# A change to a kernel

A Trainium2 kernel in raw Bass. Each change is traced through the code before it is run; then its result is given, and at the end why.

## The inputs

From the reference program:

~~~python
kernel_name = 'mk_decoder_postln_d4_seqx_r4_2b7e84'
~~~

The reference program's inputs, by name, type and shape:

~~~text
x: float32 [4, 512, 512]
ctx_512: float32 [4, 512, 128]
L0_attn_slope_rate: float32 [16, 1, 1]
L0_attn_W_qkvu: float32 [2048, 512]
L0_attn_W_out: float32 [512, 512]
L0_ffn_gate_w: float32 [512, 8]
L0_ffn_up_w: float32 [512, 2048]
L0_ffn_down_w: float32 [2048, 512]
L0_ffn_expert_weight: float32 [512, 512]
L0_ffn_ln_gamma: float32 [512]
L0_ffn_ln_beta: float32 [512]
L1_attn_qkv_w: float32 [16, 48]
L1_attn_conv_w0: float32 [8, 1, 3, 3]
L1_attn_conv_b0: float32 [8]
L1_attn_conv_w1: float32 [8, 1, 3, 3]
L1_attn_conv_b1: float32 [8]
L1_attn_proj_w: float32 [16, 16]
L1_attn_proj_b: float32 [16]
L1_attn_ln_w: float32 [16]
L1_attn_ln_b: float32 [16]
L1_xattn_Wq: float32 [128, 128]
L1_xattn_Wk: float32 [128, 128]
L1_xattn_gamma_raw: float32 []
L1_ffn_w_gate: float32 [2048, 512]
L1_ffn_w_up: float32 [2048, 512]
L1_ffn_w_down: float32 [512, 2048]
L2_attn_WQ_w: float32 [512, 512]
L2_attn_WQ_b: float32 [512]
L2_attn_WK_w: float32 [512, 512]
L2_attn_WK_b: float32 [512]
L2_attn_WV_w: float32 [512, 512]
L2_attn_WV_b: float32 [512]
L2_attn_WO_w: float32 [512, 512]
L2_attn_WO_b: float32 [512]
L2_xattn_Wq: float32 [512, 512]
L2_xattn_Wkv_expand: float32 [1024, 128]
L2_xattn_Wout: float32 [512, 512]
L2_ffn_gate_weight: float32 [64, 512]
L2_ffn_w_gate: float32 [64, 512, 192]
L2_ffn_w_up: float32 [64, 512, 192]
L2_ffn_w_down: float32 [64, 192, 512]
L3_attn_Wq: float32 [512, 512]
L3_attn_bq: float32 [512]
L3_attn_Wk: float32 [512, 512]
L3_attn_bk: float32 [512]
L3_attn_Wv: float32 [512, 512]
L3_attn_bv: float32 [512]
L3_attn_Wc: float32 [512, 512]
L3_attn_bc: float32 [512]
L3_xattn_W_k: float32 [128, 128]
L3_xattn_b_k: float32 [128]
L3_xattn_ln_gamma: float32 [512]
L3_xattn_ln_beta: float32 [512]
L3_ffn_w1: float32 [2048, 512]
L3_ffn_b1: float32 [2048]
L3_ffn_w2: float32 [512, 2048]
L3_ffn_b2: float32 [512]
~~~

## The kernel

This version passes the check below. Parts that the changes do not touch are left out, as marked.

~~~python
import numpy as np
import concourse.bass as bass
from concourse import mybir
F32 = mybir.dt.float32
BF16 = mybir.dt.bfloat16
F32R = mybir.dt.float32r
U32 = mybir.dt.uint32
I32 = mybir.dt.int32
ALU = mybir.AluOpType
ACT = mybir.ActivationFunctionType
AX = mybir.AxisListType
P = 128
NT = 16
# ... lines 14 to 17 left out
NE = 64
# ... lines 19 to 21 left out
class Engine:
# ... lines 23 to 28 left out
    def done(self, *key):
        self.n += 1
        for kk in ((), key):
            self.counted[self.name, self.stage, kk] = self.n
        return self.sems[self.stage], 1
# ... lines 34 to 38 left out
    def wait_ge(self, other, *key, stage=None):
        if key and type(key[-1]) is int and key[-1] < 0:
            return
        at = other.value(key, stage or other.stage)
        if at is None:
            assert not key or self.counted.get("first"), (self.name, other.name, key, stage)
            return
        sem, n = at
        if self.met.get(sem.name, 0) < n:
            self.met[sem.name] = n
            self.queue.wait_ge(sem, n)
# ... lines 50 to 55 left out
class Transfers:
# ... lines 57 to 59 left out
    def value(self, key, stage):
        at = self.counted.get(("dma", stage, key))
        return at and (self.sems[at[0]], at[1])
    def start(self, by, out, in_, *key, **kw):
        i, turn = self.n % len(self.sems), self.n // len(self.sems)
        self.n += 1
        if turn:
            if by.met.get(self.sems[i].name, 0) < 16 * turn:
                by.met[self.sems[i].name] = 16 * turn
                by.queue.wait_ge(self.sems[i], 16 * turn)
        by.queue.dma_start(out, in_, **kw).then_inc(self.sems[i], 16)
        self.counted["dma", self.stage, key] = i, 16 * turn + 16
class Banks:
    def __init__(self, k, aps):
        self.k, self.aps, self.n, self.by, self.at = k, aps, 0, [()] * len(aps), {}
    def take(self, *key, by):
        i = self.n % len(self.aps)
        self.n += 1
        for engine, *what in self.by[i]:
            self.k.pe.wait_ge(engine, *what)
        self.by[i], self.at[key] = by, i
        return self.aps[i]
    def of(self, *key):
        return self.aps[self.at[key]]
# ... lines 84 to 89 left out
def quad(ap):
    return ap.rearrange("p (k n) -> p k n", k=4)
def rows(ap):
    return ap.rearrange("(k p) n -> p k n", p=P)
class K:
    def __init__(self, nc, ins, out, counted):
        self.nc, self.ins, self.out = nc, ins, out
# ... lines 97 to 100 left out
        self.sp = Engine(nc, "sp", nc.sync, counted)
        self.dma = Transfers(nc, 24, counted)
        self.W = 51800
        self.arena_at = (nc.sbuf_base + 31) // 32 * 32
        self.arena = nc.alloc_sbuf_tensor("arena", [P, self.W], F32)
        self.ps = nc.alloc_psum_tensor("ps", [P, 8, 512], F32)
        self.off = 0
        self.nr = 0
        self.stages = []
    def alloc(self, shape, dt=F32):
        n = int(np.prod(shape))
        words = (n + 1) // 2 if dt == BF16 else n
        o = self.off = (self.off + 7) // 8 * 8
        self.off += words
        assert self.off <= self.W, f"sbuf {self.off}"
        return self.view(o, shape, dt)
# ... lines 117 to 122 left out
    def view(self, o, shape, dt=F32):
        n = int(np.prod(shape))
        a = self.arena[:, o:o + (n if dt != BF16 else n // 2)]
        return self.shaped(a.bitcast(dt) if dt != F32 else a, shape)
# ... lines 127 to 134 left out
    def bank(self, i, n=1):
# ... lines 136 to 153 left out
        self.dma.stage = label
        self.stages.append(label)
    def mm(self, out, lhsT, rhs, start, stop):
        return self.nc.tensor.matmul(out, lhsT, rhs, start=start, stop=stop, skip_group_check=True)
    def tr(self, out, in_):
        ident = self.idb if in_.dtype == BF16 else self.idf
        n = in_.shape[0]
        return self.nc.tensor.transpose(out, in_, ident[0:n, 0:n])
    def start(self):
        nc, dma, sp, dve, pool = self.nc, self.dma, self.sp, self.dve, self.pool
        self.X = self.alloc([NT, D])
        self.idf = self.alloc([P])
        self.idb = self.alloc([P], BF16)
        self.mq = self.alloc([P], BF16)
        self.mk = self.alloc([P], BF16)
        self.nhalf = self.alloc([32])
        self.st = self.alloc([4, 8])
        self.mv = self.alloc([4, 4])
        self.zb = [self.alloc([D]) for _ in range(4)]
        self.thr = self.alloc([NT])
        self.bsc = self.alloc([8])
        self.mex, self.mrow = self.alloc([2, 3]), self.alloc([2])
        self.base = self.off
        for e in (self.pe, self.act, dve, pool):
            e.begin("start")
        dma.stage = "start"
        self.stages.append("start")
        tmp = self.view(self.base, [3, P])
        dma.start(sp, self.idf, self.ins["c_ident"], "ident")
        dma.start(sp, tmp, self.ins["c_masks"], "masks")
        self.load_x(0)
        dve.wait_ge(dma, "masks")
        nc.vector.tensor_copy(self.idb, tmp[:, 0, :]).then_inc(*dve.done("idb"))
        nc.vector.tensor_copy(self.mq, tmp[:, 1, :]).then_inc(*dve.done("mq"))
        nc.vector.tensor_copy(self.mk, tmp[:, 2, :]).then_inc(*dve.done("mk"))
        nc.gpsimd.memset(self.nhalf, -0.5).then_inc(*pool.done("nhalf"))
# ... lines 190 to 197 left out
    def norm_rstd(self, i):
        nc, dve, pool, n = self.nc, self.dve, self.pool, i % 4
        pool.wait_ge(dve, "var", i)
        nc.gpsimd.tensor_scalar(self.mv[:, n, 2:3], self.mv[:, n, 1:2], 1e-5, 1.0, ALU.add, ALU.mult).then_inc(
            *pool.done("vareps", i))
        pool.wait_ge(pool, "vareps", i)
        nc.gpsimd.tensor_tensor(self.mv[:, n, 3:4], self.mv[:, n, 2:3], self.nhalf[:, 0:1], ALU.pow).then_inc(
            *pool.done("rstd", i))
# ... lines 206 to 210 left out
    def norm(self, i, last=NT - 1):
        self.norm_stats(i)
        if i:
            self.norm_x(i - 1)
        if i == last:
            self.norm_x(i)
# ... lines 217 to 231 left out
    pe, act, dve, dma = k.pe, k.act, k.dve, k.dma
# ... lines 233 to 280 left out
                nc.vector.tensor_copy(k.thr[:, n:n + 1], k.tm8[:, 0:1]).then_inc(*dve.done("thr", n))
            yield
def advance(part, steps):
    for _ in range(steps):
# ... lines 285 to 291 left out
    sp, dve, dma = k.sp, k.dve, k.dma
# ... lines 293 to 317 left out
    nc, dve, dma = k.nc, k.dve, k.dma
# ... lines 319 to 347 left out
def l0_attn(k):
    nc, ins, pe, act, dve, pool, sp, dma = k.nc, k.ins, k.pe, k.act, k.dve, k.pool, k.sp, k.dma
    k.stage("l0attn")
    k.off = k.base
    WQ, WO = k.alloc([4, 2048]), k.alloc([4, 512])
# ... lines 353 to 355 left out
    R, S4, OB = k.banks(0, 3), k.banks(3, 4), k.banks(7, 1)
# ... lines 357 to 368 left out
    LAGS = (0, 1, 2, 3, 4)
# ... lines 370 to 581 left out
def l0_xattn(k):
    nc, ins, pe, act, dve, pool, sp, dma = k.nc, k.ins, k.pe, k.act, k.dve, k.pool, k.sp, k.dma
    k.stage("l0xattn")
    k.off = k.base
# ... lines 586 to 604 left out
        for t4 in range(4):
# ... lines 606 to 649 left out
    def tensor():
        for what, i, j in order():
            b = i // 4
            if what == "prep2":
                bb = S1.take("kt", i, j, by=((act, "ks", i, j),))[:, 0, :].bitcast(BF16).rearrange("p (h n) -> p h n", n=P)
# ... lines 655 to 658 left out
            elif what == "qt":
                s1 = S1.take("qt", i, j, by=((act, "q", i, 2 * j + 1),))
                pe.wait_ge(pool, "qparts", i)
                for u in range(2):
                    bb = s1[:, u, :].bitcast(BF16).rearrange("p (h n) -> p h n", n=P)
# ... lines 664 to 674 left out
            elif what == "maxrows":
                bb = S1.take("mr", i, by=((dve, "mr", i),))[:, 0, 0:64].bitcast(BF16)
                pe.wait_ge(dve, "ms", i)
                k.tr(bb[0:96, :], ms).then_inc(*pe.done("mr", i))
            elif what == "second":
                v, t4 = tile(j)
                bb = S2.take("s2", i, j, by=((act, "p", i, j),))
# ... lines 682 to 696 left out
            elif what == "back":
                bb = quad(S1.take("ott", i, j, by=((dve, "oa", i, j),))[:, 0, :])
# ... lines 699 to 702 left out
    def scalar():
        for what, i, j in order():
            if what == "prep2":
# ... lines 706 to 708 left out
                bb = S1.of("kt", i, j)[:, 0, :].bitcast(BF16).rearrange("p (h n) -> p h n", n=P)
                act.wait_ge(pool, "kst0")
                nc.scalar.activation(KS[i % 2][:, :, j * P:j * P + P], bb, ACT.Copy).then_inc(*act.done("ks", i, j))
            elif what == "qt":
                s1 = S1.of("qt", i, j)
                for u in range(2):
# ... lines 715 to 717 left out
                    bb = s1[:, u, :].bitcast(BF16).rearrange("p (h n) -> p h n", n=P)
# ... lines 719 to 735 left out
        for what, i, j in order():
# ... lines 737 to 785 left out
        for what, i, j in order():
# ... lines 787 to 821 left out
def l0_ffn(k):
    nc, ins, pe, act, dve, pool, sp, dma = k.nc, k.ins, k.pe, k.act, k.dve, k.pool, k.sp, k.dma
    k.stage("l0ffn")
    k.off = k.base
# ... lines 826 to 836 left out
    YB, H, R = k.banks(0, 4).aps, k.banks(4, 2), k.banks(6, 2)
    k.ring = R
    def order():
        for t4 in range(4):
# ... lines 841 to 877 left out
        for what, n in order():
# ... lines 879 to 915 left out
    def scalar():
        for what, n in order():
# ... lines 918 to 932 left out
            elif what == "gate":
                act.wait_ge(pe, "e", n)
                act.wait_ge(dve, "scale", n)
                act.wait_ge(dve, "y", n - 4)
                nc.scalar.activation(ES[n % 4], R.of("e", n), ACT.Copy, scale=sm[:, n, 8:9]).then_inc(*act.done("e", n))
    def vector():
        for what, n in order():
            if what == "finish":
# ... lines 941 to 945 left out
                nc.vector.bn_stats(sm[:, n, 9:15], YS[n % 3]).then_inc(*dve.done("ybn", n))
                dve.wait_ge(dve, "ybn", n)
                nc.vector.bn_aggr(sm[:, n, 16:18], sm[:, n, 9:15]).then_inc(*dve.done("yvar", n))
# ... lines 949 to 952 left out
            elif what == "finish2":
# ... lines 954 to 956 left out
                nc.vector.scalar_tensor_tensor(out=k.zb[n % 4], in0=YS[n % 3], scalar=sm[:, n, 19:20], in1=XG[n % 4], op0=ALU.mult,
                                               op1=ALU.add).then_inc(*dve.done("z", n))
                k.norm(n)
            elif what == "ticks":
                advance(k.thr_parts[2], n)
            elif what == "gate":
# ... lines 963 to 965 left out
                nc.vector.tensor_tensor(sm[:, n, 8:9], sm[:, n, 0:1], sm[:, n, 1:2], ALU.add).then_inc(*dve.done("scale", n))
    def gpsimd():
        for what, n in order():
            if what == "finish":
# ... lines 970 to 973 left out
                nc.gpsimd.tensor_tensor(sm[:, n, 19:20], sm[:, n, 18:19], k.nhalf[:, 0:1], ALU.pow).then_inc(*pool.done("yrstd", n))
            elif what == "finish2":
                k.norm_rstd(n)
# ... lines 977 to 983 left out
    vector()
    gpsimd()
def l1_attn(k):
# ... lines 987 to 993 stand in the diff
    BD, BP, CW, LB, PM = k.l1_consts
    BV, BR, BL, ONE = k.alloc([3, 64]), k.alloc([64]), k.alloc([512]), k.alloc([P])
    mark = k.off
# ... lines 997 to 999 left out
    SG, AA = [k.alloc([8 - OWN, 8, 8]) for _ in range(2)], [k.alloc([8, 8, 8]) for _ in range(2)]
    A2 = [k.alloc([8, 16, 8]) for _ in range(2)]
    LE = [k.alloc([8, 8, 8]) for _ in range(3)]
# ... lines 1003 to 1012 stand in the diff
    QP = [k.bank(6 + j)[:, 0, 0:64 * OWN].rearrange("p (w i c) -> p w i c", w=OWN, i=8) for j in range(2)]
    BD1 = BD[:, 1, 192:256].rearrange("p (x c) -> p x c", c=8)
# ... lines 1015 to 1021 stand in the diff
            if n < NJ:
                yield "qk", n
            if n >= 2:
                yield "lepe", n - 2
            if 1 <= n <= NJ:
                yield "av", n - 1
            if n < NJ:
                yield "soft", n
            if n + 1 < NJ:
# ... lines 1031 to 1033 left out
            if 1 <= n <= NJ:
                yield "over", n - 1
    def group(sset, il):
        return 4 * (il % 4) + 2 * sset + il // 4
    def a2(n):
        return n if n < 8 else 8 + (n - 8) // 2
    def wait_a2(engine, n):
        c = a2(n) - 2
# ... lines 1042 to 1057 stand in the diff
        for i in range(NT):
            pe.wait_ge(dve, "x", i, stage="l0ffn")
            r = early.take("xt", i, by=((act, "xt", i),))
            for c in range(4):
# ... lines 1062 to 1066 left out
        for what, n in order():
            if what == "front" and n < 8:
                for t2 in range(2):
                    for c2 in range(2):
                        r = R.take("q", n, t2, c2, by=((act, "l", n, t2, c2),))
                        for c in range(2):
                            l = XT[:, 2 * c2 + c, (2 * n + t2) * P:(2 * n + t2) * P + P]
                            k.mm(r[:, 256 * c:256 * c + 256], l, BD[:, 0, :], True, False)
                            t = k.mm(r[:, 256 * c + 192:256 * c + 256], ONE[0:1], BR[0:1], False, True)
                        t.then_inc(*pe.done("q", n, t2, c2))
            elif what == "front":
                sset, c = (n - 8) // 4, (n - 8) % 4
                def col(il):
                    return XT[:, c, group(sset, il) * P:group(sset, il) * P + P]
                r = R.take("l", n, by=((act, "le", n),))
                k.mm(r, ONE[0:1], BL[0:1], True, False)
# ... lines 1083 to 1091 left out
            elif what == "back" and n < 8:
                pe.wait_ge(pool, "a2", n)
                for t2 in range(2):
                    r = R.take("bt", n, t2, by=((act, "yt", n, t2),))
                    for h in range(2):
                        c = 256 * t2 + 128 * h
                        t = k.tr(r[:, h * P:h * P + P], A2[a2(n) % 2].rearrange("p a b c -> p (a b c)")[:, c:c + 128])
                    t.then_inc(*pe.done("bt", n, t2))
            elif what == "back" and n % 2:
                pe.wait_ge(pool, "a2", n)
                for q4 in range(2):
                    r = R.take("bt", n, q4, by=((act, "yt", n, q4),))
                    for j in range(4):
                        t = k.tr(r[:, j * P:j * P + P], A2[a2(n) % 2][:, 4 * q4 + j].rearrange("p w c -> p (w c)"))
                    t.then_inc(*pe.done("bt", n, q4))
        pe.wait_ge(act, "yt", NJ - 1, 1)
        pe.wait_ge(dve, "attn", NJ - 1)
        pe.wait_ge(dve, "centred weights")
        for s, rl in skew(16, LAGS):
            if s == 0:
# ... lines 1112 to 1122 stand in the diff
    def scalar():
        for i in range(NT):
            act.wait_ge(pe, "xt", i)
            col = 256 * (i // 8) + 64 * (i // 4 % 2) + 16 * (i % 4)
# ... lines 1127 to 1131 left out
        for what, n in order():
            if what == "front":
# ... lines 1134 to 1136 left out
                act.wait_ge(pool, "a2", n - 3)
# ... lines 1138 to 1140 left out
                if n < 8:
                    for t2 in range(2):
                        for c2 in range(2):
                            act.wait_ge(pe, "q", n, t2, c2)
                            w = slice(4 * t2 + 2 * c2, 4 * t2 + 2 * c2 + 2)
# ... lines 1146 to 1169 left out
            elif what == "soft":
                act.wait_ge(dve, "centred", n)
                act.wait_ge(pool, "av", n - 2)
                nc.scalar.activation(SP[n % 2], SP[n % 2], ACT.Exp, scale=SCL).then_inc(*act.done("exp", n))
                act.wait_ge(act, "exp", n)
                nc.scalar.activation(SG[n % 2], SP[n % 2][:, OWN:8], ACT.Copy).then_inc(*act.done("e", n))
            elif what == "back" and n < 8:
                for t2 in range(2):
                    act.wait_ge(pe, "bt", n, t2)
                    nc.scalar.activation(YT1[:, :, (2 * n + t2) * P:(2 * n + t2) * P + P],
                                         R.of("bt", n, t2)[:, 0:256].rearrange("p (h n) -> p h n", h=2), ACT.Copy).then_inc(
                        *act.done("yt", n, t2))
            elif what == "back" and n % 2:
                sset, half = (n - 8) // 4, (n - 8) // 2 % 2
                for q4 in range(2):
                    gi = group(sset, 4 * q4) * P
                    act.wait_ge(pe, "bt", n, q4)
                    nc.scalar.activation(YT2[:, half, :].rearrange("p (l n) -> p l n", l=4)[:, :, gi:gi + P],
                                         quad(R.of("bt", n, q4)), ACT.Copy).then_inc(*act.done("yt", n, q4))
        for s, rl in skew(16, LAGS):
            if s == 0:
                act.wait_ge(pe, "r", rl)
                act.wait_ge(dve, "yss", rl - 4)
                nc.scalar.activation(Z[rl % 4], RB.of("r", rl)[:, 0, :], ACT.Square).then_inc(*act.done("ysq", rl))
# ... lines 1194 to 1197 left out
    def vector():
# ... lines 1199 to 1202 left out
        for br, b in enumerate((BR, BL)):
            b = b.rearrange("p (x c) -> p x c", c=8)
            nc.vector.tensor_copy(b, CW[:, br, 3].unsqueeze(1).to_broadcast(list(b.shape))).then_inc(*dve.done())
# ... lines 1206 to 1219 left out
        for w, name in ((BP.rearrange("p b (x c) -> p (b x) c", c=16), "weights"), (LB[:, 0, :].rearrange("p (x c) -> p x c", c=16), "bias")):
            mean = mz[0].rearrange("p a b -> p (a b)")[:, 0:32]
            dve.settle()
            nc.vector.tensor_reduce(mean, w, AX.X, ALU.add).then_inc(*dve.done())
            dve.settle()
            nc.vector.tensor_scalar(mean, mean, 1.0 / 16, None, ALU.mult).then_inc(*dve.done())
            dve.settle()
            nc.vector.tensor_tensor(w, w, mean.unsqueeze(2).to_broadcast([P, 32, 16]), ALU.subtract).then_inc(
                *dve.done("centred " + name))
        dve.also("centred weights")
        for what, n in order():
# ... lines 1231 to 1237 left out
            elif what == "soft":
# ... lines 1239 to 1242 left out
                dve.wait_ge(dve, "attn", n - 2)
# ... lines 1244 to 1255 left out
            elif what == "over":
# ... lines 1257 to 1264 left out
                dve.wait_ge(dve, "attn", n - 1)
                nc.vector.tensor_reduce(AP, PR[n % 2].rearrange("p (s c) -> p s c", c=8), AX.X, ALU.add).then_inc(*dve.done("asum", n))
                dve.wait_ge(dve, "asum", n)
                dve.wait_ge(pool, "a2", n - 2)
                nc.vector.tensor_tensor(AA[n % 2].rearrange("p w i c -> p (w i) c"), aa, r.unsqueeze(2).to_broadcast([P, 64, 8]), ALU.mult
                                        ).then_inc(*dve.done("attn", n))
        for e in (act, dve, pool, pe):
            dve.wait_ge(e, *{"act": ("yt", NJ - 1, 1), "dve": ("attn", NJ - 1), "pool": ("a2", NJ - 1), "pe": ("bt", NJ - 1, 1)}[e.name])
        for s, rl in skew(16, LAGS):
            y, z, m = Y[rl % 4], Z[rl % 4], sm[rl % 4]
# ... lines 1275 to 1281 left out
            elif s == 2:
# ... lines 1283 to 1293 left out
                dve.wait_ge(dve, "tn", rl - 4)
                nc.vector.tensor_tensor(y3, RB.of("r", rl)[:, 0, :].rearrange("p (x c) -> p x c", c=16),
                                        m[:, 3, :].unsqueeze(2).to_broadcast([P, 32, 16]), ALU.mult).then_inc(*dve.done("yn", rl))
            elif s == 3:
# ... lines 1298 to 1310 stand in the diff
        nc.gpsimd.memset(ONE, 1.0).then_inc(*pool.done("one"))
        for what, n in order():
            if what == "qk":
                pool.wait_ge(act, "l", n)
# ... lines 1315 to 1326 left out
            elif what == "lepe":
                pool.wait_ge(dve, "attn", n)
                wait_a2(pool, n)
                le, aa, o = LE[n % 3], AA[n % 2], A2[a2(n) % 2]
                if n < 8:
                    o = o.rearrange("p a b c -> p (a b c)")[:, 0:512].rearrange("p (w i c) -> p w i c", w=8, i=8)
                    nc.gpsimd.tensor_tensor(o, le, aa, ALU.add).then_inc(*pool.done("a2", n))
                else:
                    nc.gpsimd.tensor_tensor(o[:, :, 8 * (n % 2):8 * (n % 2) + 8, :], le.rearrange("p w i c -> p i w c"),
                                            aa.rearrange("p w i c -> p i w c"), ALU.add).then_inc(*pool.done("a2", n))
        for s, rl in skew(16, LAGS):
            y = Y[rl % 4]
            if s == 2:
                pool.wait_ge(dve, "yn", rl)
# ... lines 1341 to 1348 stand in the diff
    vector()
    gpsimd()
def bit_weights(k):
    k.WG, k.WU, k.WD = k.alloc([4, 2048], BF16), k.alloc([4, 2048], BF16), k.alloc([16, 512], BF16)
    k.HM = k.alloc([P])
    k.bitoff = k.off
def l1_xattn(k):
# ... lines 1356 to 1406 stand in the diff
                for j in range(2):
                    act.wait_ge(pe, "qk", i, j)
                    if i >= 2:
                        act.wait_ge(pe, "s", 4 * (i - 2) + 3)
                    nc.scalar.activation(QK[i % 2][j], R.of("qk", i, j), ACT.Copy, scale=SIM if j == 0 else 1.0).then_inc(
# ... lines 1412 to 1426 stand in the diff
        dve.settle()
        nc.vector.reciprocal(gr[:, 1:2], gr[:, 1:2]).then_inc(*dve.done())
        dve.settle()
        nc.vector.tensor_scalar(gr[:, 2:3], gr[:, 1:2], -1.0, 2.0, ALU.mult, ALU.add).then_inc(*dve.done("mixed"))
        nc.vector.tensor_scalar(gr[:, 3:4], gr[:, 1:2], 0.5, None, ALU.mult).then_inc(*dve.done("half"))
        for what, i in order():
            if what == "learned":
# ... lines 1434 to 1458 stand in the diff
    vector()
    gpsimd()
def moe_place(k):
# ... lines 1462 to 1464 left out
def l1_ffn(k):
    nc, ins, pe, act, dve, pool, sp, dma = k.nc, k.ins, k.pe, k.act, k.dve, k.pool, k.sp, k.dma
    k.stage("l1ffn")
    k.off = k.bitoff
    R = k.banks(0, 8)
# ... lines 1470 to 1474 left out
    HA, HB = ([k.alloc([2048]) for _ in range(2)] for _ in range(2))
# ... lines 1476 to 1482 left out
    early = k.W - 4104
    assert k.off <= early
    k.early2 = [k.view(early + 2048 * j, [4, 512]) for j in range(2)]
    sc = k.bsc
    HN = float(1.0 / np.sqrt(2048))
    LAG = dict(quant=0, turn=1, up=2, up2=2, hadamard=3, stats=4, scale=4, clip=4, down=5)
# ... lines 1489 to 1495 left out
    def butterfly(f, i, lv, op):
        src, dst = (HA, HB) if lv % 2 == 0 else (HB, HA)
# ... lines 1498 to 1500 left out
    def tensor():
        for what, i in order("hadamard down up turn"):
            if what == "turn":
                bb = eighths(R.take("xt", i, by=((act, "xt", i),)))
# ... lines 1505 to 1516 left out
            elif what == "hadamard":
                pe.wait_ge(dve, "u", i, 3)
                for c in range(4):
                    bb = quad(R.take("it", i, c, by=((act, "it", i, c),)))
# ... lines 1521 to 1529 left out
            elif what == "down":
                pe.wait_ge(act, "yb", i)
                for c in range(2):
                    bb = eighths(R.take("yt", i, c, by=((act, "yt", i, c),)))
                    for j in range(8):
                        t = k.tr(bb[:, j, :], YB[i % 2][:, (8 * c + j) * P:(8 * c + j + 1) * P])
                    t.then_inc(*pe.done("yt", i, c))
                r = R.take("y", i, by=((dve, "z", i),))
                for j in range(16):
                    pe.wait_ge(act, "yt", i, j // 8)
                    t = k.mm(r, YT[i % 2][:, j, :], k.WD[:, j, :], j == 0, j == 15)
                t.then_inc(*pe.done("y", i))
    def scalar():
        for what, i in order("hadamard scale down up clip up2 turn quant"):
# ... lines 1544 to 1548 left out
            elif what in ("up", "up2"):
                for c in (0, 1) if what == "up" else (2, 3):
# ... lines 1551 to 1554 left out
                    nc.scalar.activation(SG[n % 3], R.of("g", i, c), ACT.Silu, scale=sm[:, i, 2:3]).then_inc(*act.done("g", i, c))
# ... lines 1556 to 1586 left out
        for what, i in order("quant stats hadamard clip down up"):
# ... lines 1588 to 1645 left out
        for what, i in order("hadamard down"):
            if what == "hadamard":
                pool.wait_ge(dve, "b1", i)
                butterfly(nc.gpsimd.tensor_tensor, i, 2, ALU.add).then_inc(*pool.done("b2", i))
                butterfly(nc.gpsimd.tensor_tensor, i, 2, ALU.subtract).then_inc(*pool.done("b2", i))
# ... lines 1651 to 1677 left out
    sp, dve, dma = k.sp, k.dve, k.dma
# ... lines 1679 to 1700 left out
    nc, dve, dma = k.nc, k.dve, k.dma
# ... lines 1702 to 1730 left out
def route_place(k, spare, pairs, wide, big):
    at = [0] * len(spare)
# ... lines 1733 to 1753 left out
    pe, act, dve, dma = k.pe, k.act, k.dve, k.dma
# ... lines 1755 to 1797 left out
def route_dve(k, what, i, ring):
    nc, pe, act, dve, pool, dma = k.nc, k.pe, k.act, k.dve, k.pool, k.dma
    j = i % 2
    ee, mm, rw, sc, t8, s8 = k.rEE[j], k.rMM[j], k.rRW[j], k.rSC[j], k.rT8[j], k.rS8[j]
# ... lines 1802 to 1842 left out
        nc.vector.tensor_scalar(k.rIX[j].bitcast(U32), s8, -1.0, None, ALU.add).then_inc(*dve.done("at", i))
# ... lines 1844 to 1848 left out
    elif what == "table":
# ... lines 1850 to 1862 left out
        nc.vector.tensor_copy(PF[:, 2, :], ring.of("before")[:, 0:NE]).then_inc(*dve.done("before"))
        dve.wait_ge(dve, "before")
        for a in range(2):
            at, c = k.rIO[:, a:a + 1], 4 * NE * a
# ... lines 1867 to 1887 left out
        nc.vector.tensor_scalar(k.mrow.bitcast(U32), EX[:, 1, :, 3], 1024.0, None, ALU.min).then_inc(*dve.done("row"))
# ... lines 1889 to 1892 left out
    dve, pool, dma = k.dve, k.pool, k.dma
# ... lines 1894 to 1899 left out
def l2_attn(k):
    nc, ins, pe, act, dve, pool, sp, dma = k.nc, k.ins, k.pe, k.act, k.dve, k.pool, k.sp, k.dma
    k.stage("l2attn")
    k.off = k.base
    SC = float(32) ** -0.5
    WQ, WK = k.early2
    WV, WO = k.alloc([4, 512]), k.alloc([4, 512])
    BQ, BK, BV, BO = k.alloc([4]), k.alloc([4]), k.alloc([512]), k.alloc([512])
# ... lines 1908 to 1913 left out
    SEL, stg = k.alloc([4, P], BF16), k.alloc([4, P])
    mres, RZ, MX, ONE = k.alloc([16]), k.alloc([512]), k.alloc([2, 4, 4]), k.alloc([32])
# ... lines 1916 to 1918 left out
    CT = [WK[:, 1, :], WK[:, 2, :], WK[:, 3, :], WV[:, 1, :]]
    S, R, OB, ZB = k.banks(0, 2, 2), k.banks(4, 2), k.banks(6, 1), k.banks(7, 1)
# ... lines 1921 to 1936 left out
        for t4 in range(4):
            yield "xt", t4
        for what in ("q", "k"):
# ... lines 1940 to 1990 left out
        for what, n in order():
# ... lines 1992 to 2020 left out
    def tensor():
        part = ternary_pe(k, R)
        for what, n in order():
# ... lines 2024 to 2100 left out
            elif what == "pv":
                m, kt = divmod(u, 4)
                _, q0 = seen(kt)
                if kt == 0:
                    ob = OB.take("o", n // 4, by=((dve, "ot", n // 4),))
                    zb = ZB.take("z", n // 4, by=((dve, "rz", n // 4),))
# ... lines 2107 to 2132 left out
        for what, n in order():
# ... lines 2134 to 2168 left out
        for what, n in order():
# ... lines 2170 to 2221 left out
        for what, n in order():
# ... lines 2223 to 2240 left out
def l3_attn(k):
    nc, pe, act, dve, pool, dma = k.nc, k.pe, k.act, k.dve, k.pool, k.dma
    k.stage("l3attn", soft=True)
    k.off = k.base
    SC = float(32) ** -0.5
    WQ, WK, WV, WO = k.early
    BQ, BK, BV, BO = k.early_b
    second = [k.alloc([4, 512]) for _ in range(4)]
    assert k.off <= k.sums_end
    k.off = k.sums_end
# ... lines 2251 to 2254 left out
    SM = k.alloc([2, 5, 16])
    S, R = k.banks(0, 3, 2), k.banks(6, 2)
    heads = [slice(32 * g, 32 * g + 32) for g in range(4)]
    def order():
        for t4 in range(4):
# ... lines 2260 to 2279 left out
        for what, n in order():
# ... lines 2281 to 2327 left out
    def scalar():
        act.wait_ge(dma, "early_bq", stage="l2ffn")
        act.wait_ge(dma, "early_bk", stage="l2ffn")
        for what, n in order():
# ... lines 2332 to 2337 left out
            elif what in ("q", "k"):
# ... lines 2339 to 2341 left out
                nc.scalar.activation((QT if what == "q" else KT)[b % 2][:, m, :], R.of(what, n), ACT.Identity,
                                     bias=(BQ if what == "q" else BK)[:, m:m + 1]).then_inc(*act.done(what, n))
            elif what == "first":
# ... lines 2345 to 2347 left out
                for g in range(4):
# ... lines 2349 to 2351 left out
                    nc.scalar.activation(JK[g % 2][:, 0:keys], S.of("s", n, g // 2)[:, g % 2, 0:keys], ACT.Exp,
                                         bias=SM[:, i % 2, 0, h:h + 1], scale=SC, accum_out=SM[:, i % 2, 1, h:h + 1]).then_inc(
# ... lines 2354 to 2361 left out
        for what, n in order():
# ... lines 2363 to 2401 left out
        for what, n in order():
# ... lines 2403 to 2410 left out
def l2_ffn(k):
    nc, ins, pe, act, dve, pool, sp, dma = k.nc, k.ins, k.pe, k.act, k.dve, k.pool, k.sp, k.dma
    k.stage("l2ffn")
    k.off = k.base
# ... lines 2415 to 2417 left out
    ER, GB = k.alloc([768]), k.alloc([2, 2 * P])
# ... lines 2419 to 2432 left out
    R = k.banks(0, 8)
# ... lines 2434 to 2442 left out
        of = {}
# ... lines 2444 to 2504 left out
        for what, n in blocks():
# ... lines 2506 to 2539 left out
        for what, n in blocks():
# ... lines 2541 to 2552 left out
        for what, n in blocks():
# ... lines 2554 to 2594 left out
        for what, n in blocks():
# ... lines 2596 to 2615 left out
def l3_xattn(k):
    nc, ins, pe, act, dve, pool, sp, dma = k.nc, k.ins, k.pe, k.act, k.dve, k.pool, k.sp, k.dma
    k.stage("l3xattn")
    k.off = k.base
    k.tW1, k.tW2 = k.ralloc([4, 2048]), k.ralloc([16, 512])
    k.ternoff = k.off
    CT, WK, bk, GB = k.alloc([4, 512]), k.alloc([P]), k.alloc([1]), k.alloc([2, 512])
# ... lines 2623 to 2629 left out
    R = k.banks(0, 8)
    SC = float(512) ** -0.5
    LAGS = (0, 1, 2, 3)
# ... lines 2633 to 2731 left out
                nc.gpsimd.tensor_tensor(z, z, GB[:, 1, :], ALU.add).then_inc(*pool.done("zb", i))
# ... lines 2733 to 2739 left out
def l3_ffn(k):
    nc, ins, pe, act, dve, pool, sp, dma = k.nc, k.ins, k.pe, k.act, k.dve, k.pool, k.sp, k.dma
    k.stage("l3ffn")
    k.off = k.ternoff
# ... lines 2744 to 2749 left out
    YB, H, R = k.banks(0, 4).aps, k.banks(4, 2), k.banks(6, 2)
    def order():
        for t4 in range(4):
# ... lines 2753 to 2778 left out
        for what, n in order():
# ... lines 2780 to 2809 left out
    def scalar():
        act.wait_ge(dma, "b1")
        for what, n in order():
# ... lines 2813 to 2818 left out
            elif what == "up":
# ... lines 2820 to 2822 left out
                nc.scalar.activation(HF[n % 2], H.of("h", n), ACT.Gelu, bias=B1[:, m:m + 1]).then_inc(*act.done("hf", n))
                act.wait_ge(pe, "yd", n - 4, 3) if n >= 4 else None
                nc.scalar.activation(HH[n % 4], H.of("h", n), ACT.Gelu, bias=B1[:, m:m + 1]).then_inc(*act.done("hh", n))
    def vector():
        for what, n in order():
# ... lines 2828 to 2838 left out
            elif what == "finish":
# ... lines 2840 to 2842 left out
                nc.vector.tensor_tensor(k.zb[n % 4], YS[n % 3], YB[n % 4], ALU.add).then_inc(*dve.done("z", n))
                k.norm(n)
    def gpsimd():
        pool.wait_ge(dma, "b2")
        for what, n in order():
            if what == "finish":
                pool.wait_ge(dve, "z", n - 3)
                nc.gpsimd.tensor_tensor(YS[n % 3], k.X[:, n, :], B2, ALU.add).then_inc(*pool.done("xb", n))
                k.norm_rstd(n)
# ... lines 2852 to 2856 left out
def layout(a):
# ... lines 2858 to 2860 left out
    def rep(x, *shape):
        return np.ascontiguousarray(np.broadcast_to(np.asarray(x), shape))
    d = {}
    d["x"] = np.asarray(a["x"])
    d["ctx_512"] = np.asarray(a["ctx_512"])
# ... lines 2866 to 2871 stand in the diff
    s = np.asarray(a["L0_attn_slope_rate"]).reshape(16)
    d["slope_k"] = rep(s, P, 16)
    d["slope_q"] = np.ascontiguousarray(np.repeat(s.reshape(4, 4).T, 32, axis=0))
# ... lines 2875 to 2878 left out
def layout_rest(a, d, T, rep, f):
    for n in ("L0_ffn_up_w", "L0_ffn_down_w", "L0_ffn_expert_weight", "L0_ffn_gate_w", "L3_attn_Wq"):
        d[n] = np.asarray(a[n])
    d["L0_ffn_ln"] = rep(np.stack([np.asarray(a["L0_ffn_ln_gamma"]), np.asarray(a["L0_ffn_ln_beta"])]), P, 2, 512)
# ... lines 2883 to 2888 left out
    while len(h) < P:
        h = np.block([[h, h], [h, -h]]).astype(f)
# ... lines 2891 to 2897 left out
    for lab, names, tr in (("L2_attn", ("WQ", "WK", "WV", "WO"), True), ("L3_attn", ("q", "k", "v", "c"), False)):
        for n, o in zip(names, "qkvo"):
            w, b = (f"{lab}_{n}_w", f"{lab}_{n}_b") if tr else (f"{lab}_W{n}", f"{lab}_b{n}")
            d[f"{lab}_{o}"] = T(a[w]) if tr else np.asarray(a[w])
# ... lines 2902 to 2927 left out
    c0, c1 = np.asarray(a["L1_attn_conv_w0"])[:, 0], np.asarray(a["L1_attn_conv_w1"])[:, 0]
# ... lines 2929 to 2953 left out
        k.dma.stage = "out"
# ... lines 2955 to 2963 left out
        ins = {name[3:]: nc.dram_tensor(name, v.shape, mybir.dt.from_np(v.dtype), kind="ExternalInput").ap()
               for name, v in arrays.items()}
# ... lines 2966 to 2970 left out
~~~

## The check

Each version is built for the chip and then run in the instruction-level simulator with its race detector on. The run must end, and the outputs must be finite and agree with the reference within bounds. A version can fail by a data race, a semaphore race, a deadlock, NaN or inf, wrong values, a read of memory that it has not written, or a refusal by the build. The simulator fills memory that was never written with NaN and refuses most reads of bytes that still belong to an earlier tile.

## Change 1, to the kernel above

~~~diff
--- before.py
+++ after.py
@@ -987,7 +987,6 @@
     nc, ins, pe, act, dve, pool, sp, dma = k.nc, k.ins, k.pe, k.act, k.dve, k.pool, k.sp, k.dma
     k.stage("l1attn", soft=True)
     k.off = k.l1_off
-    xt_off = k.off
     OWN = 4
     XT = k.alloc([4, 2048])
     YT1, YT2 = k.alloc([2, 2048]), k.alloc([2, 2048])
@@ -1003,10 +1002,14 @@
     mz = [k.alloc([3, 64]) for _ in range(2)]
     assert k.off <= k.W
     k.off = mark
+    k.tn_off = (k.off + 7) // 8 * 8
     TN = k.alloc([16, 16, 32])
     Y, Z = ([k.alloc([512]) for _ in range(4)] for _ in range(2))
     sm = [k.alloc([4, 32]) for _ in range(4)]
-    OUT = k.view(xt_off, [NT, 512])
+    k.l1_next_off = k.off
+    k.TN, k.l1_next = TN, [k.alloc(shape) for shape in ([2, 32], [4, 512], [2, P], [4])]
+    k.l1_next_end = k.off
+    assert k.off <= k.W
     early, R, RB = k.banks(4, 2), k.banks(0, 3), k.banks(0, 4, 2)
     AP = k.bank(3)[:, 0, :]
     SP = [k.bank(4 + j)[:, 0, :].rearrange("p (w i j) -> p w i j", w=8, i=8) for j in range(2)]
@@ -1015,7 +1018,7 @@
     XV = XT.rearrange("p k (l r) -> p (k l) r", l=4)
     SCL = float(8) ** -0.5
     NJ = 16
-    LAGS = (0, 1, 2, 3)
+    LAGS = (0, 1, 2, 4)
     def order():
         yield "front", 0
         for n in range(NJ + 2):
@@ -1042,16 +1045,10 @@
         if c >= 0:
             engine.wait_ge(pe, "bt", c if c < 8 else 2 * c - 7, 1)
     def loads():
-        for rl in range(16):
-            sp.wait_ge(dve, "tn", rl)
-        sp.wait_ge(pe, "r", 15)
-        for p8 in (0, 2, 1, 3, 4, 6, 5, 7):
-            sset, lh, b2 = p8 // 4, p8 // 2 % 2, p8 % 2
-            bb = 2 * sset + b2
-            for c4 in range(4):
-                src = TN[16 * p8:16 * p8 + 16].rearrange("p (t c) r x -> p c t (r x)", c=4)[:, c4]
-                p0 = 32 * c4 + lh
-                dma.start(sp, OUT[p0:p0 + 31:2, 4 * bb:4 * bb + 4, :], src, "out", bb, lh, c4)
+        for e in (act, dve, pool, pe):
+            sp.wait_ge(e, *{"act": ("yt", NJ - 1, 1), "dve": ("attn", NJ - 1), "pool": ("a2", NJ - 1), "pe": ("bt", NJ - 1, 1)}[e.name])
+        for a, n in zip(k.l1_next, ("c_windows", "ctx_T", "L1_xattn_W", "L1_gamma")):
+            dma.start(sp, a[:, 0:1] if n == "L1_gamma" else a, ins[n], n)
     def tensor():
         pe.wait_ge(dma, "c_perm", stage="l0ffn")
         pe.wait_ge(act, stage="l0ffn")
@@ -1112,11 +1109,11 @@
                 r = RB.take("r", rl, by=((dve, "tn", rl),))
                 c0 = 512 * (rl // 4) + rl % 4
                 c1 = c0 + 509
+                k.mm(r[:, 0, :], ONE[0:1], LB[0:1, 0, :], True, False)
                 for h in range(2):
                     o = r[:, 0, 256 * h:256 * h + 256]
-                    k.mm(o, YT1[:, h, c0:c1:4], BP[:, 0, :], True, False)
-                    k.mm(o, YT2[:, h, c0:c1:4], BP[:, 1, :], False, False)
-                    k.mm(o, ONE[0:1], LB[0:1, 0, 256 * h:256 * h + 256], False, True)
+                    k.mm(o, YT1[:, h, c0:c1:4], BP[:, 0, :], False, False)
+                    k.mm(o, YT2[:, h, c0:c1:4], BP[:, 1, :], False, h == 1)
                 for c in range(4):
                     t = k.tr(r[:, 1, c * P:c * P + P], XT[:, c, c0:c1:4])
                 t.then_inc(*pe.done("r", rl))
@@ -1298,13 +1295,6 @@
                 dve.wait_ge(pool, "yb", rl)
                 nc.vector.tensor_tensor(TN[:, :, rl, :].rearrange("p c x -> p x c"), RB.of("r", rl)[:, 1, :].rearrange(
                     "p (x c) -> p x c", c=16), y3, ALU.add).then_inc(*dve.done("tn", rl))
-        for i in range(NT):
-            for lh in range(2):
-                for c4 in range(4):
-                    dve.wait_ge(dma, "out", i // 4, lh, c4)
-            dve.wait_ge(dve, "x", i - 4)
-            nc.vector.tensor_tensor(k.zb[i % 4], k.X[:, i, :], OUT[:, i, :], ALU.add).then_inc(*dve.done("z", i))
-            k.norm(i)
     def gpsimd():
         pool.wait_ge(pe, stage="l0ffn")
         pool.wait_ge(dve, stage="l0ffn")
@@ -1341,8 +1331,6 @@
                 nc.gpsimd.tensor_tensor(y, y, LB[:, 1, :], ALU.mult).then_inc(*pool.done("yg", rl))
                 pool.wait_ge(pool, "yg", rl)
                 nc.gpsimd.tensor_tensor(y, y, LB[:, 2, :], ALU.add).then_inc(*pool.done("yb", rl))
-        for i in range(NT):
-            k.norm_rstd(i)
     loads()
     tensor()
     scalar()
@@ -1356,51 +1344,67 @@
     nc, ins, pe, act, dve, pool, sp, dma = k.nc, k.ins, k.pe, k.act, k.dve, k.pool, k.sp, k.dma
     k.stage("l1xattn")
     k.off = k.base
+    TN, (SEL, CT, W, gr) = k.TN, k.l1_next
     R = k.banks(0, 8)
     bit_weights(k)
-    CT, W, gr = k.alloc([4, 512]), k.alloc([2, P]), k.alloc([4])
+    AL = [k.alloc([4, 512]) for _ in range(2)]
+    assert k.off <= k.tn_off
+    k.off = k.tn_off + 8192
     QK = [[k.alloc([512]) for _ in range(2)] for _ in range(2)]
-    SS = [k.alloc([512]) for _ in range(3)]
-    WK = [k.alloc([512]) for _ in range(2)]
-    AL = [k.alloc([4, 512]) for _ in range(2)]
-    BB, XS = ([k.alloc([512]) for _ in range(2)] for _ in range(2))
+    WK, XS = ([k.alloc([512]) for _ in range(2)] for _ in range(2))
+    assert k.off <= k.l1_next_off
+    k.off = k.l1_next_end
+    Z = [k.zb, [k.alloc([512]) for _ in range(4)]]
+    ST, MV = k.alloc([2, 4, 8]), k.alloc([2, 4, 8])
     def order():
-        for b in range(5):
-            if b < 4:
-                yield "sims", b
-                for t4 in range(4):
-                    yield "learned", 4 * b + t4
-            if b:
-                for t4 in range(4):
-                    yield "mix", 4 * b - 4 + t4
+        for t in range(NT + 6):
+            if 5 <= t < NT + 5:
+                yield "mix", t - 5
+            if t < NT:
+                if t % 4 == 0:
+                    yield "sims", t // 4
+                yield "learned", t
+                yield "move", t
+            if 1 <= t <= NT:
+                yield "x1", t - 1
+            if t >= 6:
+                yield "x2", t - 6
     def loads():
-        dma.start(sp, CT, ins["ctx_T"], "ct")
-        dma.start(sp, W, ins["L1_xattn_W"], "w")
-        dma.start(sp, gr[:, 0:1], ins["L1_gamma"], "gamma")
         dma.start(sp, k.HM, ins["c_hadamard"], "hm")
         for n, w in enumerate((k.WG, k.WU, k.WD)):
             dma.start(sp, w.rearrange("p a b -> p (a b)"), k.bD[n], "bits", n)
     def tensor():
         for what, i in order():
             if what == "sims":
-                pe.wait_ge(dma, "ct")
-                pe.wait_ge(dma, "w")
                 for j in range(2):
                     r = R.take("qk", i, j, by=((act, "qk", i, j),))
                     k.mm(r, W[:, j, :], CT[:, i, :], True, True).then_inc(*pe.done("qk", i, j))
             elif what == "learned":
-                r = R.take("s", i, by=((act, "s", i),))
+                r = R.take("s", i, by=((dve, "al", i),))
                 q, kt = QK[i // 4 % 2]
                 pe.wait_ge(act, "qk", i // 4, 1)
                 k.mm(r, q[:, i % 4 * P:i % 4 * P + P], kt, True, True).then_inc(*pe.done("s", i))
+            elif what == "move":
+                half, b2, t4 = i // 8, i // 4 % 2, i % 4
+                r = R.take("m", i, by=((dve, "z1", i),))
+                src = slice(64 * half, 64 * half + 64)
+                for c4 in range(4):
+                    t = k.mm(r[32 * c4:32 * c4 + 32], SEL[src, b2, :], TN[src, 4 * t4 + c4].rearrange("p r x -> p (r x)"), True, True)
+                t.then_inc(*pe.done("m", i))
             elif what == "mix":
-                r = R.take("at", i, by=((dve, "sym", i),))
+                r = R.take("at", i, by=((dve, "z2", i),))
+                al, c = AL[i // 4 % 2], slice(i % 4 * P, i % 4 * P + P)
                 pe.wait_ge(dve, "al", i // 4 * 4 + 3)
+                k.mm(r, k.idf, al[:, i % 4, :], True, False)
                 for m in range(4):
-                    t = k.tr(quad(r)[:, m, :], AL[i // 4 % 2][:, m, i % 4 * P:i % 4 * P + P])
+                    t = k.mm(r[:, m * P:m * P + P], al[:, m, c], k.idf, False, m == 3)
                 t.then_inc(*pe.done("at", i))
+    def apply(u, i):
+        n = i % 4
+        act.wait_ge(pool, f"root{u}", i)
+        nc.scalar.activation(k.X[:, i, :], Z[u][n], ACT.Identity, bias=MV[:, u, n, 4:5], scale=MV[:, u, n, 3:4]).then_inc(
+            *act.done(f"x{u}", i))
     def scalar():
-        act.wait_ge(dma, "gamma")
         nc.scalar.activation(gr[:, 1:2], gr[:, 0:1], ACT.Exp, scale=-1.0).then_inc(*act.done("gamma"))
         for what, i in order():
             if what == "sims":
@@ -1412,15 +1416,24 @@
                         *act.done("qk", i, j))
             elif what == "learned":
                 act.wait_ge(pe, "s", i)
-                act.wait_ge(dve, "al", i - 3)
-                nc.scalar.activation(SS[i % 3], R.of("s", i), ACT.Copy).then_inc(*act.done("s", i))
-                act.wait_ge(act, "s", i)
                 act.wait_ge(dve, "al", i - 2)
-                nc.scalar.activation(WK[i % 2], SS[i % 3], ACT.Sigmoid).then_inc(*act.done("sig", i))
+                nc.scalar.activation(WK[i % 2], R.of("s", i), ACT.Sigmoid).then_inc(*act.done("sig", i))
+            elif what == "x1":
+                apply(1, i)
             elif what == "mix":
-                act.wait_ge(dve, "z", i - 2)
+                act.wait_ge(dve, "z2", i - 2)
                 act.wait_ge(dve, "mixed")
+                act.wait_ge(act, "x1", i)
                 nc.scalar.activation(XS[i % 2], k.X[:, i, :], ACT.Copy, scale=gr[:, 2:3]).then_inc(*act.done("xs", i))
+            elif what == "x2":
+                apply(0, i)
+    def stats(u, i):
+        n = i % 4
+        dve.wait_ge(dve, f"z{2 - u}", i)
+        dve.wait_ge(pool, f"root{u}", i - 4)
+        nc.vector.bn_stats(ST[:, u, n, 0:6], Z[u][n]).then_inc(*dve.done(f"bn{u}", i))
+        dve.wait_ge(dve, f"bn{u}", i)
+        nc.vector.bn_aggr(MV[:, u, n, 0:2], ST[:, u, n, 0:6]).then_inc(*dve.done(f"var{u}", i))
     def vector():
         dve.wait_ge(act, "gamma")
         nc.vector.tensor_scalar(gr[:, 1:2], gr[:, 1:2], 1.0, None, ALU.add).then_inc(*dve.done())
@@ -1434,25 +1447,38 @@
                 dve.wait_ge(act, "sig", i)
                 if i >= 8:
                     dve.wait_ge(pe, "at", i // 4 * 4 - 5)
-                    dve.wait_ge(dve, "sym", i // 4 * 4 - 5)
-                nc.vector.scalar_tensor_tensor(out=AL[i // 4 % 2][:, i % 4, :], in0=SS[i % 3], scalar=k.thr[:, i:i + 1], in1=WK[i % 2],
-                                               op0=ALU.is_ge, op1=ALU.mult).then_inc(*dve.done("al", i))
+                nc.vector.scalar_tensor_tensor(out=AL[i // 4 % 2][:, i % 4, :], in0=R.of("s", i), scalar=k.thr[:, i:i + 1],
+                                               in1=WK[i % 2], op0=ALU.is_ge, op1=ALU.mult).then_inc(*dve.done("al", i))
+            elif what == "move":
+                dve.wait_ge(pe, "m", i)
+                dve.wait_ge(act, "x1", i - 4)
+                nc.vector.tensor_tensor(Z[1][i % 4], R.of("m", i), k.X[:, i, :], ALU.add).then_inc(*dve.done("z1", i))
+                stats(1, i)
             elif what == "mix":
                 dve.wait_ge(pe, "at", i)
-                dve.wait_ge(dve, "al", i // 4 * 4 + 3)
-                dve.wait_ge(dve, "z", i - 2)
-                nc.vector.tensor_tensor(BB[i % 2], AL[i // 4 % 2][:, i % 4, :], R.of("at", i), ALU.add).then_inc(*dve.done("sym", i))
-                dve.wait_ge(dve, "sym", i)
                 dve.wait_ge(act, "xs", i)
-                dve.wait_ge(dve, "x", i - 4)
+                dve.wait_ge(act, "x0", i - 4)
                 dve.wait_ge(dve, "half")
-                nc.vector.scalar_tensor_tensor(out=k.zb[i % 4], in0=BB[i % 2], scalar=gr[:, 3:4], in1=XS[i % 2], op0=ALU.mult,
-                                               op1=ALU.add).then_inc(*dve.done("z", i))
-                k.norm(i)
+                nc.vector.scalar_tensor_tensor(out=Z[0][i % 4], in0=R.of("at", i), scalar=gr[:, 3:4], in1=XS[i % 2], op0=ALU.mult,
+                                               op1=ALU.add).then_inc(*dve.done("z2", i))
+                stats(0, i)
+    def root(u, i):
+        n = i % 4
+        m = MV[:, u, n, :]
+        pool.wait_ge(dve, f"var{u}", i)
+        pool.wait_ge(act, f"x{u}", i - 4)
+        nc.gpsimd.tensor_scalar(m[:, 2:3], m[:, 1:2], 1e-5, 1.0, ALU.add, ALU.mult).then_inc(*pool.done(f"vareps{u}", i))
+        nc.gpsimd.tensor_scalar(m[:, 5:6], m[:, 0:1], -1.0, 1.0, ALU.mult, ALU.mult).then_inc(*pool.done(f"mean{u}", i))
+        pool.wait_ge(pool, f"vareps{u}", i)
+        nc.gpsimd.tensor_tensor(m[:, 3:4], m[:, 2:3], k.nhalf[:, 0:1], ALU.pow).then_inc(*pool.done(f"rstd{u}", i))
+        pool.wait_ge(pool, f"rstd{u}", i)
+        nc.gpsimd.tensor_tensor(m[:, 4:5], m[:, 5:6], m[:, 3:4], ALU.mult).then_inc(*pool.done(f"root{u}", i))
     def gpsimd():
         for what, i in order():
-            if what == "mix":
-                k.norm_rstd(i)
+            if what == "move":
+                root(1, i)
+            elif what == "mix":
+                root(0, i)
     loads()
     tensor()
     scalar()
@@ -2866,6 +2892,7 @@
     ident = np.eye(P, dtype=f)
     i, j = np.arange(P)[None, :], np.arange(P)[:, None]
     d["c_ident"] = ident
+    d["c_windows"] = np.stack([(j % 32 // 16 == b) & (2 * (j % 16) + j % 64 // 32 == i) for b in range(2)], 1)[:, :, 0:32].astype(f)
     d["c_masks"] = np.stack([ident, np.where(i > j, f(NEG), f(0)), np.where(j > i, f(NEG), f(0))], 1).astype(f)
     d["c_iota"] = np.stack([i + 1 + 0 * j, np.where(i >= j, i - j, 1e30), 127 - j + 0 * i], 1).astype(f)
     d["c_block"] = (i // 32 == j // 32).astype(f)
~~~

### Trace

1. The hunks, in order.
- `xt_off` is removed.
- `k.tn_off` and `k.l1_next` (SEL [2,32], CT [4,512], W [2,P], gr [4]) are allocated behind `sm`, in the arena region reused from `mark`. `OUT` is removed.
- `LAGS` becomes (0,1,2,4).
- l1_attn `loads()`: the "out" DMAs give way to four DMAs into `k.l1_next`, keyed by input name in stage l1attn.
- PSUM "r": one full-width bias matmul opens the group, the rest have start False.
- l1_attn loses the DVE residual loop, `k.norm(i)` and `k.norm_rstd(i)`.
- l1_xattn: new allocations (AL, QK, WK, XS, Z, ST, MV), new `order()`, DMA waits removed, new "move" matmuls with SEL and TN, "mix" by matmuls, `apply`, `stats`, `root`.
- `layout` gains `c_windows`.

2. Bank "r". `k.mm(r[:, 0, :], ONE[0:1], LB[0:1, 0, :], True, False)` writes 128 partitions by 512 columns, one bank, and sets every written-bit. The four later matmuls add on columns 0:256 and 256:512. The transposes go to `r[:, 1]`, the next bank. One start in `r[:, 0]`, so the accumulation is sound.

3. LAGS and the ring `RB = k.banks(0, 4, 2)`, four slots of two banks. PE takes "r" rl at tick rl and waits `(dve, "tn", rl-4)`, which DVE now issues at tick rl. Is there a cycle? DVE's stage 2 of rl, at tick rl+2, waits "tn" rl-4 from tick rl: earlier. "tn" rl-4 needs pool "yb" rl-4, from tick rl-2. Within tick rl, DVE stage 1 belongs to rl-1 and depends on PE "r" rl-1, which needs only "tn" rl-5. The order inside `skew` and any DVE stage 0 are left out.

4. New loads in l1_attn. They write memory above `mark`, shared with SG, AA, A2. SP waits on act "yt" 15, dve "attn" 15, pool "a2" 15 and pe "bt" 15, the same four waits that DVE makes before it writes Y. These close the write-after-read on the region. TN is 8192 words, Y and Z 4096, sm 512, so `l1_next_off` = tn_off + 12800.

5. Who orders the readers of CT, W, gr, SEL after those DMAs? The old `pe.wait_ge(dma, "ct")`, `pe.wait_ge(dma, "w")` and `act.wait_ge(dma, "gamma")` are removed, and no wait on "c_windows", "ctx_T", "L1_xattn_W" or "L1_gamma" is printed. The only order left is `k.stage("l1xattn")`, called without `soft=True`. Its body is left out, so this step stays open. The printed code does lean on that call for engine order: the new "move" reads `TN` on PE with no wait on the l1attn "tn" 15. Whether it also covers DMA completions is not printed.

6. Space in l1_xattn. QK takes 4×512 words, WK and XS 4×512, total 4096 from tn_off + 8192, ending at tn_off + 12288 ≤ tn_off + 12800. TN stays untouched. `assert k.off <= k.tn_off` needs base + 6144×2 + 128 + 4096 = base + 16512, with WG, WU, WD at 4096 words each: the correct sum is 12288 + 128 + 4096 = 16512. `mark` lies above XT, YT1, YT2 (16384 words) plus BV, BR, BL, ONE (896), starting at `l1_off`, so the assert holds if `l1_off` is not below `base`.

7. "move" indices. The old DMA took TN partition 16·p8+q, with p8 = 4·sset + 2·lh + b2, to OUT partition 32·c4 + lh + 2q, tile 4·(2·sset+b2)+t. For tile i, half = sset, and the source partition inside the half is 32·lh + 16·b2 + q. `c_windows` is 1 where j%32//16 == b and column = 2·(j%16) + j%64//32 = 2q + lh. This matches. Tile 13: half 1, b2 1, t4 1, partitions 64:128, TN blocks 4 to 7. SEL and TN start at the same partition, and the outputs start at 0, 32, 64, 96. All four matmuls share one row tile and write different quadrants, each with its own start, which the Trainium skill, PSUM — Partial Sum Buffer, gives as independent.

8. "mix". The identity matmul writes `al[:, i%4, :]` with start True, then `al[:, m, c]` as lhsT against `k.idf` adds its transpose on 128 columns. This equals the old BB. AL reuse: "al" 8 waits PE "at" 3; "mix" 3 falls at tick 8 ahead of "learned" 8, and needs "al" 3 only. For i=12, "at" 7 is at tick 12. Closed.

9. Bank "s" is read by ACT (Sigmoid) and then DVE; `dve.wait_ge(act, "sig", i)` separates them, and the release is `(dve, "al", i)`. The ring of 8 takes about three banks a tick, each released by an event of the same tick. "mix" t-5 on DVE waits act "xs" (needs "x1" t-5, tick t-4) and "x0" t-9 (tick t-3). No cycle appears.

10. X, Z, ST, MV across engines. "x1" i overwrites `k.X[:, i]` after root1 i, which follows var1 i, bn1 i and "z1" i, the reader of X. XS waits `act "x1" i`. "x0" i overwrites X after root0 i, which follows "z2" i, which waits "xs" i. Z[1] reuse waits "x1" i-4, Z[0] waits "x0" i-4. `stats` waits root i-4, which followed var i-4. All closed.

11. Inside `root`. "vareps" is count n, "mean" n+1, "rstd" n+2. Does the last instruction's read of `m[:, 5:6]` follow its write? `pool.wait_ge(pool, f"vareps{u}", i)` waits for n only; `pool.wait_ge(pool, f"rstd{u}", i)` waits for n+2. All three increment the one stage semaphore by 1, and n+2 is reached only when all three increments have landed, "mean" among them. The read is ordered. Can the wait for n be met by "mean" instead of "vareps"? The Trainium skill, GPSIMD Engine Reference, says an instruction completes when all eight cores are done, and each core runs its share in order, so "vareps" completes first.

12. Removed "x" events. The second norm is now signalled as act "x0", not dve "x". A wait in l1_ffn on the old key would trip the `assert` in `wait_ge`. The "quant" lines are left out; `k.stage("l1ffn")` is not soft, and the printed lines show no such wait.

13. Weighing. No printed line leads to a certain fault. Indices, accumulation groups, bank releases and buffer rotations close on quoted lines. The riskiest new accesses are PE's reads of W, CT and SEL and ACT's read of `gr[:, 0:1]`, whose only order after the l1attn DMAs is the line `k.stage("l1xattn")`; if that call does not wait for transfers, a data race would come first. A deadlock from the lag of 4 or a build refusal over a stale key ranks lower. The forecast is a pass.

Verdict before the run: it passes the check (chance of passing: 62 in 100).

### Result

The version passed the check. It also gave the right result on a Trainium2 chip.

## Why change 1 passed

A near version failed with a data race:

~~~text
PsumBankConflict: PSUM bank conflict (core 0): PE WRITE(ps) and the earlier PE WRITE(ps) both use PSUM bank 3, partitions 0-31, and nothing orders them: the earlier instruction is PE instruction #5239 and engine PE is only synchronized with PE instructions through #5237. PSUM collision: two Tensor Engine matmuls from different row tiles (stationary operands at SBUF partitions 0 and 32, tiling mode 32x32) write the same PSUM bank quadrant (partitions 0-31 and 0-31) without ordering. The PE array runs different row tiles of one tiling mode concurrently; on trn2 this is NRT error 1004 (PSUM_COLLISION) at 4 or more fp32 columns per matmul and silently wrong sums at 1-2 columns.
[cut]
~~~

From that version to this one:

~~~diff
--- before.py
+++ after.py
@@ -1388,9 +1388,7 @@
                 half, b2, t4 = i // 8, i // 4 % 2, i % 4
                 r = R.take("m", i, by=((dve, "z1", i),))
-                for lh in range(2):
-                    src = slice(64 * half + 32 * lh, 64 * half + 32 * lh + 32)
-                    for c4 in range(4):
-                        t = k.mm(r[32 * c4:32 * c4 + 32], SEL[src, b2, :], TN[src, 4 * t4 + c4].rearrange("p r x -> p (r x)"),
-                                 lh == 0, lh == 1)
+                src = slice(64 * half, 64 * half + 64)
+                for c4 in range(4):
+                    t = k.mm(r[32 * c4:32 * c4 + 32], SEL[src, b2, :], TN[src, 4 * t4 + c4].rearrange("p r x -> p (r x)"), True, True)
                 t.then_inc(*pe.done("m", i))
             elif what == "mix":
~~~

The most fragile place was the new "move" step, where four matmuls write one PSUM bank with no wait between them. The Trainium skill, PSUM — Partial Sum Buffer, states the rule: column tiles may share a bank on disjoint partitions, but different row tiles may not write one bank at the same time, and software must order them.

`src = slice(64 * half, 64 * half + 64)` keeps this right. All four matmuls of a trip take `SEL` and `TN` from one start partition, 0 or 64, so they share a row tile. Each writes its own quadrant `r[32 * c4:32 * c4 + 32]` with start and stop both True. One 64-row contraction suffices because `c_windows` sends partition 32·lh + 16·b2 + q of the half to column 2q + lh, so the two lh groups fill odd and even columns.

The near version split `src` by `lh` into 32-row pieces and accumulated them. For half 0 the stationary operands started at partitions 0 and 32, as the message names, and both wrote partitions 0-31 of bank 3 under queue order alone. The earlier instruction #5239 is likely the `lh == 0`, `c4 == 0` matmul. The message and the skill page agree: error 1004 at 4 or more fp32 columns, and these matmuls write 512.

The trace in hindsight. The forecast was right. Step 7 decided it: one row tile, four quadrants, a start each. It cited the skill only for independent quadrants and did not state the row-tile hazard, and step 13 ranked the removed DMA waits as riskier than "move".

Step 9 holds in "each released by an event of the same tick": the banks "qk", "s", "m" and "at" all are. Step 1 is false in placing `k.tn_off` behind `sm`: it is set at `mark`, just ahead of `TN`, and only `k.l1_next` lies behind `sm`; steps 4 and 6 use it correctly. Step 6 gives its sum twice, 16512 both times, which is right.

Steps 3, 5, 6 and 12 rested on left-out lines: `skew`, the body of `stage`, `l1_off`, the "quant" lines. The pass settles them for this version: no deadlock at lag 4, no race on W, CT, SEL or gr, no assert tripped.

To carry over. When a change adds matmuls that contract over fewer than 128 partitions, list for each the start partition of its operands and the bank and quadrant it writes. Two matmuls from different row tiles of one tiling mode into one bank and quadrant need a wait or an explicit drain between them, or one matmul spanning both row ranges.
